# Two decoder layers with cross-attention and a top-two expert feed-forward

A Trainium2 kernel in Tile, and a series of changes to it. Each change is traced through the code, then its result is given.

The kernel runs eight batches of 256 tokens through attention, then routes each token to two of eight experts. `scatter` copies each token's row into `xs` once per chosen expert, and `x_rows` stores the residual into the first half of `ys[SLOTS:, :]`, while the second half is filled with zeros. 15 early tiles and 24 late tiles of 128 slots load expert weights on the SP queue, run both matrix products, and accumulate into `ys` by indirect DMA from GpSimd: a token's first expert into the first half, its second into the second half. The accumulates share the no-dependence group "outputs", because no two of them touch one row; the `x_rows` stores of batches from `EARLY` on join it too, and all other accesses of `ys` keep their tracked dependences. At the end `y` and `y2` load the two halves, identity matmuls add them in PSUM, and a layer norm writes the output.

## The inputs

The reference program's inputs, by name, type and shape:

~~~text
x: float32 [8, 256, 256]
ctx_1024: float32 [8, 256, 256]
L0_xattn_mmha_wq: float32 [256, 256]
L0_xattn_mmha_wq_b: float32 [256]
L0_xattn_mmha_wk: float32 [256, 256]
L0_xattn_mmha_wk_b: float32 [256]
L0_xattn_mmha_wv: float32 [256, 256]
L0_xattn_mmha_wv_b: float32 [256]
L0_xattn_mmha_wo: float32 [256, 256]
L0_xattn_mmha_wo_b: float32 [256]
L0_xattn_mha_wq: float32 [256, 256]
L0_xattn_mha_wq_b: float32 [256]
L0_xattn_mha_wk: float32 [256, 256]
L0_xattn_mha_wk_b: float32 [256]
L0_xattn_mha_wv: float32 [256, 256]
L0_xattn_mha_wv_b: float32 [256]
L0_xattn_mha_wo: float32 [256, 256]
L0_xattn_mha_wo_b: float32 [256]
L0_xattn_ln1_g: float32 [256]
L0_xattn_ln1_b: float32 [256]
L0_xattn_ln2_g: float32 [256]
L0_xattn_ln2_b: float32 [256]
L0_xattn_ln3_g: float32 [256]
L0_xattn_ln3_b: float32 [256]
L0_xattn_ffn_w1: float32 [256, 1024]
L0_xattn_ffn_b1: float32 [1024]
L0_xattn_ffn_w2: float32 [1024, 256]
L0_xattn_ffn_b2: float32 [256]
L1_xattn_sa_wq: float32 [256, 256]
L1_xattn_sa_bq: float32 [256]
L1_xattn_sa_wk: float32 [256, 256]
L1_xattn_sa_bk: float32 [256]
L1_xattn_sa_wv: float32 [256, 256]
L1_xattn_sa_bv: float32 [256]
L1_xattn_sa_wo: float32 [256, 256]
L1_xattn_sa_bo: float32 [256]
L1_xattn_ca_wq: float32 [256, 256]
L1_xattn_ca_bq: float32 [256]
L1_xattn_ca_wk: float32 [256, 256]
L1_xattn_ca_bk: float32 [256]
L1_xattn_ca_wv: float32 [256, 256]
L1_xattn_ca_bv: float32 [256]
L1_xattn_ca_wo: float32 [256, 256]
L1_xattn_ca_bo: float32 [256]
L1_xattn_ln1_g: float32 [256]
L1_xattn_ln1_b: float32 [256]
L1_xattn_ln2_g: float32 [256]
L1_xattn_ln2_b: float32 [256]
L1_xattn_ln3_g: float32 [256]
L1_xattn_ln3_b: float32 [256]
L1_xattn_router_w: float32 [256, 8]
L1_xattn_router_b: float32 [8]
L1_xattn_e_w1: float32 [8, 256, 1024]
L1_xattn_e_b1: float32 [8, 1024]
L1_xattn_e_w2: float32 [8, 1024, 256]
L1_xattn_e_b2: float32 [8, 256]
~~~

## The kernel

This version passes the check below. Parts that the changes do not touch are left out, as marked.

~~~python
from contextlib import ExitStack
import concourse.bass as bass
import concourse.tile as tile
from concourse import mybir
from concourse.bass import ts
from concourse.masks import make_causal_mask, make_identity
from concourse._compat import with_exitstack
FP = mybir.dt.float32
AF = mybir.ActivationFunctionType
ALU = mybir.AluOpType
AX = mybir.AxisListType
PSUM = bass.MemoryType.PSUM
P = 128
B, S, D = 8, 256, 256
H, DK = 16, 16
NT = S // P
NC = D // P
FF = 1024
NF = FF // P
NE = 8
TILES = B * NT
EPS = 1e-5
MASKED = -1e30
ISQ = 0.25
ATTN = [
# ... lines 26 to 30 left out
V_BQ, V_BK, V_BV = (0, 10, 12, 14), (2, 16, 18, 20), (8, 22, 24, 26)
V_LN, V_B1 = (4, 28, 32, 36, 40), 44
V_FIRST, V_ROWS = 10, 52
LNS = ["L0_xattn_ln1", "L0_xattn_ln2", "L0_xattn_ln3", "L1_xattn_ln1", "L1_xattn_ln2"]
SLOTS_OF = dict(
# ... lines 36 to 39 left out
CAP = B * S
SLOTS = 39 * P
MT = SLOTS // P
EARLY = 6
MA = min(15, -(-(EARLY * 2 * S - NE * (P - 1)) // P))
MB = MT - MA
RARE = 3
ROW = D + 2 * NE
CLEAR = 12
EPS_US = 0.02
PAIR_US = 0.3
TURN_US = {"all": 0.1, "rows": 0.21, "columns": 0.145}
TABLE_US = 1.3
STEP = 0.28
class Value:
    def __init__(self, store, name, shape=None, dtype=FP):
        self.store, self.name, self.shape, self.dtype = store, name, shape, dtype
        self.writers, self.readers = [], []
        self.slot = self.tile = None
        self.left, self.free, self.at = 0, 0.0, 0.0
class Piece:
    __slots__ = "engine busy delay emit deps values half kind batch rank then waits ready done".split()
class Plan:
    def __init__(self, stores):
        self.stores = stores
        self.free = {k: [0.0] * n for k, (n, _) in stores.items()}
        self.pieces = []
        self.batch = 0
        self.under_way = None
    def put(self, value, slot, at):
        value.slot, value.free, value.at = slot, at, at
        self.free[value.store][slot] = None
        self.make(value)
        return value
    def make(self, v):
        if v.tile is None:
            v.tile = self.stores[v.store][1](v)
    def add(self, engine, busy, delay, emit, reads=(), writes=(), changes=(), half=None, deps=(), kind=None, rank=None):
        w = Piece()
        w.rank = rank
        w.engine, w.busy, w.delay, w.emit, w.half = engine, busy, delay, emit, half
        w.kind = kind or ("all" if half is None else "rows")
        need = list(deps)
        for v in reads:
            need += v.writers
        for v in changes:
            need += v.writers + v.readers
        for v in writes:
            need += v.readers
        for v in reads:
            v.readers.append(w)
        for v in (*writes, *changes):
            v.writers.append(w)
        w.values = list(dict.fromkeys([*reads, *writes, *changes]))
        if self.under_way is not None:
            w.values.append(self.under_way)
        for v in w.values:
            v.left += 1
        w.deps = list(dict.fromkeys(need))
        w.batch = self.batch
        w.then, w.waits, w.done = [], len(w.deps), None
        w.ready = max((v.at for v in w.values), default=0.0)
        for d in w.deps:
            d.then.append(w)
        self.pieces.append(w)
        return w
    def slots_at(self, pieces):
        need = {}
        for v in dict.fromkeys(v for w in pieces for v in w.values):
# ... lines 109 to 117 left out
    def take(self, w, start, busy):
# ... lines 119 to 129 left out
        for n in w.then:
            n.waits -= 1
            n.ready = max(n.ready, w.done)
            if not n.waits:
                self.open[n.engine].append(n)
        self.open[w.engine].remove(w)
    def order(self):
# ... lines 137 to 141 left out
        for b, pieces in of.items():
            for i, w in enumerate(pieces):
                w.rank = b * STEP + i / len(pieces)
        self.open = {e: [w for w in self.pieces if w.engine == e and not w.waits] for e in engines}
        idle = dict.fromkeys(engines, 0.0)
        kind = table = None
# ... lines 148 to 168 left out
            def rank(c):
                lone = e == "PE" and c[1].half is not None and partner(*c) is None
                return (lone, c[1].rank)
# ... lines 172 to 204 left out
def decoder_layers(ctx: ExitStack, tc: tile.TileContext, a: dict, out: bass.AP):
    nc = tc.nc
    const = ctx.enter_context(tc.tile_pool(name="const", bufs=1))
    def ctile(name, shape):
        return const.tile(shape, FP, name=name, tag=name)
    x_in = a["x"].rearrange("b (t p) d -> b p t d", p=P)
    out_rows = out.rearrange("b s d -> (b s) d")
    ctx_in = a["ctx_1024"].rearrange("b (t p) d -> b p t d", p=P)
    ident = ctile("ident", [P, P])
    make_identity(nc, ident)
    nhalf = ctile("nhalf", [P, NT])
    nc.gpsimd.memset(nhalf, -0.5)
# ... lines 217 to 226 left out
    b1v = ctile("b1v", [P, NF, NE])
    w1_rows = a["L1_xattn_e_w1"].rearrange("e (p c) f -> (e p) (c f)", c=NC)
    w2_rows = a["L1_xattn_e_w2"].rearrange("e (a p j) d -> (e a p) (j d)", p=P, j=2)
    def load_w1(w1, rows):
        nc.sync.dma_start(out=w1.rearrange("p c f -> p (c f)"), in_=w1_rows[rows, :])
    def load_w2(w2, rows):
        nc.sync.dma_start(
            out=w2.rearrange("p (a j) d -> p a (j d)", j=2),
            in_=w2_rows[rows, :].rearrange("(a p) x -> p a x", p=P),
        )
    scatters = []
    xs = tc.dram_tile([NE * CAP + P, ROW], FP, name="xs")
    ys = tc.dram_tile([SLOTS + 2 * B * S, D], FP, name="ys")
    def tb(name, *shape):
        return ctile(name, [P, *shape])
    def tt(o, x, y, op):
        nc.vector.tensor_tensor(o, x, y, op)
    def table_of(name, n):
        return tb("mine" + name, n, NE), const.tile(
            [P, n, 2], mybir.dt.int32, name="regs" + name, tag="regs" + name
        )
    mine_a, regs_a = table_of("_a", MA)
    mine_b, regs_b = table_of("_b", MB)
    taken = tb("taken", NE)
    t_after, t_more = tb("after", max(MA, MB), NE), tb("more", NE, CAP // P)
    t_cum, t_where = tb("cum", NE, NE), tb("where", max(MA, MB), 2)
    begin, end, tiles = tb("begin", NE), tb("end", NE), tb("tiles", NE)
    t_late, t_row, t_gap = (tb(n, max(MA, MB)) for n in ("late", "row", "gap"))
    def slot_table(tokens, early):
        n = MA if early else MB
        mine, regs = (mine_a, regs_a) if early else (mine_b, regs_b)
        after, where = t_after[:, 0:n, :], t_where[:, 0:n, :]
        late, row, gap = t_late[:, 0:n], t_row[:, 0:n], t_gap[:, 0:n]
        no = tile_no[:, 0:n, :]
        def over_n(t):
            return t.unsqueeze(1).to_broadcast([P, n, NE])
        def tiles_of():
            count = tokens().unsqueeze(2).to_broadcast([P, NE, CAP // P])
            tt(t_more, count, steps[1] if early else steps[0], ALU.is_ge if early else ALU.is_gt)
            nc.vector.tensor_reduce(tiles, t_more, AX.X, ALU.add)
            if not early:
                tt(tiles, tiles, taken, ALU.subtract)
            tt(t_cum, upto, tiles.unsqueeze(1).to_broadcast([P, NE, NE]), ALU.mult)
            nc.vector.tensor_reduce(end, t_cum, AX.X, ALU.add)
            tt(begin, end, tiles, ALU.subtract)
# ... lines 272 to 299 left out
    def row_begins(regs, i):
        return nc.sync.value_load(regs[0:1, i, 1:2], min_val=0, max_val=NE * CAP)
    def expert_row(regs, i):
        return nc.sync.value_load(regs[0:1, i, 0:1], min_val=0, max_val=(NE - 1) * P)
    def turn_rows(xp, xg):
        xgc = xg[:, 0:D].rearrange("s (p c) -> s c p", c=NC)
        for c in range(NC):
            nc.tensor.transpose(xp[:, c, :], xgc[:, c, :], ident)
    def biases_of(bsel, b1, mine):
        tt(bsel, b1v, mine.unsqueeze(1).to_broadcast([P, NF, NE]), ALU.mult)
        nc.vector.tensor_reduce(b1, bsel, AX.X, ALU.add)
    def rows_of(sel, gt, to, xg, mine, own):
        tt(
            sel,
            xg[:, D:].rearrange("p (k e) -> p k e", e=NE),
            mine.unsqueeze(1).to_broadcast([P, 2, NE]),
            ALU.mult,
        )
        nc.vector.tensor_reduce(gt, sel, AX.X, ALU.add)
        nc.vector.tensor_scalar(to, gt[:, 1:2], own, None, ALU.max)
    def hidden(hp, half, w1, xT):
        cols = w1.rearrange("p c (a q j) -> p c a j q", q=P, j=2)
        for fi in range(NF // 2):
            f = half * (NF // 2) + fi
            for c in range(NC):
                nc.tensor.matmul(
                    hp[:, fi, :],
                    lhsT=cols[:, c, f // 2, f % 2, :],
                    rhs=xT[:, c, :],
                    start=(c == 0),
                    stop=(c == NC - 1),
                )
    def gelu(h, hp, half, b1):
        for fi in range(NF // 2):
            f = half * (NF // 2) + fi
            nc.scalar.activation(h[:, f, :], hp[:, fi, :], AF.Gelu, bias=b1[:, f : f + 1])
    def outputs(yp, h, w2, part=range(NF)):
        for f in part:
            nc.tensor.matmul(yp, lhsT=h[:, f, :], rhs=w2[:, f, :], start=(f == 0), stop=(f == NF - 1))
    adds, late_rows_of_x = [], []
    def add_rows(to, yo, behind=()):
        ins = nc.gpsimd.indirect_dma_start(
            out=ys[:, :],
            out_offset=bass.IndirectOffsetOnAxis(ap=to, axis=0),
            in_=yo,
            in_offset=None,
            compute_op=ALU.add,
        )
        tc.declare_no_dep(ins.ins, group="outputs", reason="no two slots of tokens share a row")
        tc.add_to_no_dep_group("outputs", ins.ins)
        after_all(ins, behind, "the rows of x that are added to")
        adds.append(ins.ins)
    def after_all(ins, writes, reason):
        for w in writes:
            tc.add_manual_dep(
                ins.ins,
                w.name,
                mybir.DependencyInfo(mybir.DependencyClass.Sync, mybir.DependencyReason.DATA),
                reason=reason,
            )
    def over_tiles(row, n):
        return row.unsqueeze(1).to_broadcast([P, n, D])
    wpool = ctx.enter_context(tc.tile_pool(name="wpool", bufs=1))
    psum = ctx.enter_context(tc.tile_pool(name="psum", bufs=1, space=PSUM))
    def wtile(name, shape, dtype=FP):
        return wpool.tile(shape, dtype, name=name, tag=name)
    def bank_tile(slot, shape, name):
        return psum.tile(shape, FP, name=name, tag=f"bank{slot}")
    aw4 = [wtile(f"aw{n}", [P, 2, 4, NC, D]) for n in range(2)]
    wide = wtile("wide", [P, (SLOTS_OF["m"] + 4 * SLOTS_OF["v"]) * NT * P])
    to_late = wtile("to_late", [P, 10], mybir.dt.uint32)
    def as_expert(n):
        first, second = (aw4[n][:, i].rearrange("p k c d -> p (k c d)") for i in range(2))
        return first.rearrange("p (c f) -> p c f", c=NC), second.rearrange("p (f d) -> p f d", f=NF)
    with ExitStack() as st:
        stage = st.enter_context(tc.tile_pool(name="stage", bufs=1))
        work = st.enter_context(tc.tile_pool(name="work", bufs=1))
        def slot_tile(v):
            return work.tile(v.shape, v.dtype, name=v.name, tag=f"{v.store}{v.slot}")
# ... lines 379 to 382 left out
        def parts(t, n):
            step = t.shape[-1] // n
            return [t[:, k * step : (k + 1) * step] for k in range(n)]
# ... lines 386 to 399 left out
        KB_US = 240.0
        given = {}
        def load(name, kb, rank, emit, value=None, engine="SP", reads=()):
            if value is None:
                value = given[name] = Value("given", name)
            busy = kb / KB_US if engine == "SP" else 0.5
            plan.add(engine, busy, 2.0, emit, reads, [value], rank=rank)
            return value
        nc.gpsimd.memset(warm, 0.0)
        nc.scalar.copy(warm, warm)
        vrows = stage.tile([V_FIRST, P], FP, name="vrows", tag="vrows")
        vrows2 = stage.tile([V_ROWS - V_FIRST, P], FP, name="vrows2", tag="vrows2")
        def vector_rows(at, n, name):
            t, at = (vrows, at) if at < V_FIRST else (vrows2, at - V_FIRST)
            nc.scalar.dma_start(out=t[at : at + n, :], in_=a[name].rearrange("(c p) -> c p", p=P))
        def ln_vectors(i):
            vector_rows(V_LN[i], NC, LNS[i] + "_g")
            vector_rows(V_LN[i] + 2, NC, LNS[i] + "_b")
# ... lines 418 to 454 left out
        def load_weights(i, k, rank):
            name = ATTN[i][dict(q=0, k=2, v=4, o=6)[k]]
            t = aw[i][k] = aw4[i // 2][:, i % 2, "kqvo".index(k)]
            src = a[name].rearrange("(c p) d -> p c d", p=P)
            load(f"w{k}{i}", 256, rank, lambda: nc.sync.dma_start(out=t, in_=src))
        def load_row(pool, name, rank, given_as):
            t = pool.tile([P, D], FP, name="r_" + name, tag="r_" + name)
            src = a[name].partition_broadcast(P)
            load(given_as, 128, rank, lambda: nc.sync.dma_start(out=t, in_=src))
            return t
        def load_x(store, name, src, b, rank):
            v = Value(store, f"{name}_{b}", [P, NT, D])
            return load(None, 256, rank, lambda: nc.sync.dma_start(out=v.tile, in_=src[b]), v)
        def load_bias(i, rank):
            aw[i]["bo"] = load_row(wpool, ATTN[i][7], rank, f"bo{i}")
# ... lines 470 to 504 left out
        erows = stage.tile([4 * NE, 2 * P], FP, name="erows", tag="erows")
# ... lines 506 to 510 left out
        ):
            load("rows", 32, 0.8, lambda t=t, src=src: nc.sync.dma_start(out=t, in_=src), given.get("rows"))
        def fill(dst, row, needs):
            blocks = dst.rearrange("(n p) r -> p n r", p=P)
            n = blocks.shape[1]
            for n0 in range(0, n, CLEAR):
                part = blocks[:, n0 : min(n0 + CLEAR, n), :]
                src = row.unsqueeze(1).to_broadcast(list(part.shape))
                kb = part.shape[1] * P * part.shape[2] * 4 / 1024
                plan.add(
                    "SP",
                    kb / KB_US,
                    2.0,
                    lambda part=part, src=src: nc.sync.dma_start(out=part, in_=src),
                    needs,
                    rank=fill_rank[0],
                )
                fill_rank[0] += 0.02
# ... lines 529 to 541 left out
        def later(us, emit):
            plan.add("POOL", us, 0.1, emit, changes=[routing], rank=0.1)
        def numbers(name, shape, pattern, base=0, mult=0):
            t = const.tile(shape, FP, name=name, tag=name)
            later(
                0.25,
                lambda: nc.gpsimd.iota(
                    t,
                    pattern=pattern,
                    base=base,
                    channel_multiplier=mult,
                    allow_small_or_imprecise_dtypes=True,
                ),
            )
            return t
        def count(name, shape, pattern):
            return numbers(name, [P, *shape], pattern)
        rev = numbers("rev", [P, NE], [[-1, NE]], NE)
        first_slot = numbers("first_slot", [P, NE], [[CAP, NE]])
        out_row = numbers("out_row", [P, TILES, 1], [[P, TILES], [0, 1]], SLOTS, 1)
        own_row = numbers("own_row", [P, MT], [[P, MT]], 0, 1)
        ones = ctile("ones", [P, P])
        later(0.2, lambda: nc.gpsimd.memset(ones, 1.0))
        before = ctile("before", [P, P])
        later(
            0.3,
            lambda: nc.gpsimd.affine_select(
                out=before,
                in_=ones,
                compare_op=ALU.is_ge,
                fill=0.0,
                base=-1,
                pattern=[[1, P]],
                channel_multiplier=-1,
            ),
        )
        empty = stage.tile([P, ROW], FP, name="empty", tag="empty")
        later(0.3, lambda: nc.gpsimd.memset(empty, 0.0))
        fill(xs[:, :], empty, [routing])
        fill(ys[0:SLOTS, :], empty[:, 0:D], [routing])
        fill(ys[SLOTS + B * S :, :], empty[:, 0:D], [routing])
        fill(out_rows, ln_rows[3, "b"], [given["ln3b"]])
        steps = [
            numbers(f"steps{k}", [P, NE, CAP // P], [[0, NE], [P, CAP // P]], k * P)
            for k in range(2)
        ]
        tile_no = count("tile_no", [max(MA, MB), NE], [[1, max(MA, MB)], [0, NE]])
        upto = count("upto", [NE, NE], [[1, NE], [-1, NE]])
        later(0.4, lambda: nc.gpsimd.tensor_scalar(upto, upto, 0.0, None, ALU.is_ge))
        e_row = count("e_row", [NE], [[P, NE]])
        cap_row = count("cap_row", [NE], [[CAP, NE]])
        hot_sum = [const.tile([P, NT + 1, NE], FP, name=f"hs{b}", tag=f"hs{b}") for b in range(B)]
        later(0.1, lambda: nc.gpsimd.memset(hot_sum[0][:, 0, :], 0.0))
        add = plan.add
        def bank(name, *shape):
            return Value("bank", name, [P, *shape])
        def pe(n, emit, reads, writes, columns=256, passes=2, **kw):
            busy = n * passes * columns / 256 * 0.2145
            return add("PE", busy, 0.25, emit, reads, writes, **kw)
        def dve(columns, emit, reads=(), writes=(), changes=(), **kw):
            return add("DVE", 0.07 + columns * 0.00104, 0.15, emit, reads, writes, changes, **kw)
        def act(columns, emit, reads=(), writes=(), changes=(), more=0.0, **kw):
            busy = 0.07 + more + columns * 0.00082
            return add("ACT", busy, 0.2, emit, reads, writes, changes, **kw)
        def pool(columns, emit, reads=(), writes=(), changes=(), **kw):
            busy = 0.1 + columns * 0.00228
            return add("POOL", busy, 0.1, emit, reads, writes, changes, **kw)
        def transposed(x, ln=None):
            ps, xT = bank("tps", NC, S), Value("hT", "hT", [P, NC, S])
            def turn():
                for t in range(NT):
                    for c in range(NC):
                        nc.tensor.transpose(
                            ps.tile[:, c, ts(t, P)], x.tile[:, t, ts(c, P)], ident
                        )
# ... lines 617 to 631 left out
            return xT
        def matmuls(ps, pairs):
            for n, (lhsT, rhs) in enumerate(pairs):
                nc.tensor.matmul(ps, lhsT=lhsT, rhs=rhs, start=(n == 0), stop=(n == len(pairs) - 1))
# ... lines 636 to 690 left out
            def rows(j, s, n):
                return slice(32 * j, 32 * j + (32 if s else n))
            def steps(sc, lhsT, rhs, at):
                def step(s, n):
                    nc.tensor.matmul(
                        sc[n].tile[:, at(s), :], lhsT=lhsT(s, n), rhs=rhs(s, n), start=True, stop=True
                    )
                return [[lambda s=s, n=n: step(s, n) for n in range(2)] for s in range(2)]
# ... lines 699 to 703 left out
                        def lhsT(s, n, half=half, qc=qc):
                            return q[c].tile[rows(2 * half + n, s, DK), s, ts(qc, P)]
                        def rhs(s, n, half=half, keys=keys):
                            return k[c].tile[rows(2 * half + n, s, DK), s, 0:keys]
# ... lines 708 to 743 left out
                def turn():
                    for qc in range(NT):
                        nc.tensor.transpose(ps.tile[:, ts(qc, P)], m[c].tile[:, qc, :], ident)
# ... lines 747 to 760 left out
                        def lhsT(s, n, half=half, kc=kc):
                            return k[c].tile[rows(2 * half + n, s, DK + 1), s, ts(kc, P)]
                        def rhs(s, n, half=half, q0=q0):
                            return q[c].tile[rows(2 * half + n, s, DK + 1), s, q0:S]
# ... lines 765 to 772 left out
                        def exp(n, half=half, kc=kc, q0=q0, sc=sc):
                            nc.scalar.activation(
                                p.tile[:, kc, 2 * half + n, :, q0:S], sc[n].tile, AF.Exp, scale=ISQ
                            )
# ... lines 777 to 834 left out
                def turn_back():
                    for t in range(NT):
                        nc.tensor.transpose(back.tile[:, ts(t, P)], o.tile[:, t, :], ident)
# ... lines 838 to 872 left out
        def turned_vectors(name, rows, at, layers):
            n = rows.shape[0]
            ps, turned = Value("bank", "vps", [P, n]), Value("given", name)
            pe(1, lambda: nc.tensor.transpose(ps.tile, rows, ident[:n, :n]), [given[name]], [ps], P, 1)
            dve(20, lambda: nc.vector.tensor_copy(vT[:, at : at + n], ps.tile), [ps], [turned])
            given[name] = turned
            for i in layers:
                dve(150, lambda i=i: key_biases(i), [turned], [given.setdefault(f"kb{i}", Value("given", f"kb{i}"))])
# ... lines 881 to 890 left out
            def copy():
                for j in range(2):
                    nc.vector.tensor_copy(
                        b1v.rearrange("p (a j) e -> p j e a", j=2)[:, j],
                        ps.tile[:, j, :].rearrange("p (e a) -> p e a", a=4),
                    )
# ... lines 897 to 903 left out
            def widen():
                at = V_BV[i]
                row = vT[:, at : at + NC].unsqueeze(2)
                nc.vector.tensor_copy(wide.tile, row.to_broadcast([P, NC, P]))
# ... lines 908 to 927 left out
        def new_x(name):
            return Value("x", name, [P, NT, D])
        def plus_row(x, row, deps=(), row_is=None):
            xb = Value("xb", "xb", [P, NT, D])
            pool(
# ... lines 933 to 938 left out
            return xb
        def gain_and_bias(hn, v, i, part=slice(None), deps=()):
            gain, bias = ln_rows[i, "g"], ln_rows[i, "b"]
            pool(
# ... lines 943 to 960 left out
            def stats(t):
                nc.vector.bn_stats(st.tile[:, t, 0:6], x.tile[:, t, :])
                nc.vector.bn_aggr(st.tile[:, t, 6:8], st.tile[:, t, 0:6])
# ... lines 964 to 1030 left out
        def route(b, xT, rows):
# ... lines 1032 to 1040 left out
            rt = Value("rt", "rt", [P, NT, 5 * NE + 4 * NE + 9])
            def field(name):
                if name in names:
                    return rt.tile[:, :, NE * names.index(name) : NE * names.index(name) + NE]
                if name in ("hot", "picked"):
                    at = 5 * NE + (name == "picked") * 2 * NE
                    return rt.tile[:, :, at : at + 2 * NE].rearrange("p t (k e) -> p t k e", e=NE)
                at = 9 * NE + ["top", "m0", "m1", "at", "", "g", ""].index(name)
                n = 2 if name in ("at", "g") else 1
                return rt.tile[:, :, at : at + n]
            def wide(t):
                return t.to_broadcast([P, NT, NE])
            def over(t):
                return t.unsqueeze(1).to_broadcast([P, NT, NE])
            def tt(o, x, y, op):
                return dve(
                    16, lambda: nc.vector.tensor_tensor(o(), x(), y(), op), changes=[rt]
                )
            def F(name):
                return lambda: field(name)
            def W(name):
                return lambda: wide(field(name))
            def reduce(o, x, op):
                dve(
                    16, lambda: nc.vector.tensor_reduce(field(o), x(), AX.X, op), changes=[rt]
                )
            def hot(n):
                return lambda: field("hot")[:, :, n, :]
            dve(
# ... lines 1070 to 1115 left out
            def count():
                matmuls(rank.tile, [(before, field("both")), (ones, hs[:, 0:NT, :])])
# ... lines 1118 to 1130 left out
            reduce("at", F("picked"), ALU.add)
            to = Value("to", "to", [P, NT, 2], mybir.dt.uint32)
            dve(16, lambda: nc.vector.tensor_copy(to.tile, field("at")), [rt], [to])
            def g(n):
                return lambda: field("g")[:, :, n : n + 1]
            tt(g(1), F("m1"), F("m0"), ALU.subtract)
            act(16, lambda: nc.scalar.activation(g(1)(), g(1)(), AF.Exp), changes=[rt], kind="exp")
            dve(
                16,
                lambda: nc.vector.tensor_scalar(g(0)(), g(1)(), 1.0, None, ALU.add),
                changes=[rt],
            )
            dve(16, lambda: nc.vector.reciprocal(g(0)(), g(0)()), changes=[rt])
            tt(g(1), g(1), g(0), ALU.mult)
            tt(
                F("picked"),
                F("hot"),
                lambda: field("g").unsqueeze(3).to_broadcast([P, NT, 2, NE]),
                ALU.mult,
            )
            comb = lambda: rows.tile[:, :, D : D + NE]
            row_done = dve(
                16,
                lambda: nc.vector.tensor_tensor(
                    comb(), field("picked")[:, :, 0, :], field("picked")[:, :, 1, :], ALU.add
                ),
                [rt],
                [rows],
            )
            dve(
                16,
                lambda: nc.vector.scalar_tensor_tensor(
                    rows.tile[:, :, D + NE :],
                    field("hot")[:, :, 1, :],
                    float(B * S),
                    wide(out_row[:, b * NT : (b + 1) * NT, :]),
                    ALU.mult,
                    ALU.add,
                ),
                [rt, given["routing"]],
                [rows],
            )
            def scatter(t, n):
                ins = nc.gpsimd.indirect_dma_start(
                    out=xs[:, :],
                    out_offset=bass.IndirectOffsetOnAxis(ap=to.tile[:, t, n : n + 1], axis=0),
                    in_=rows.tile[:, t, :],
                    in_offset=None,
                )
                tc.declare_no_dep(ins.ins, group="rows", reason="no two tokens share a slot")
                tc.add_to_no_dep_group("rows", ins.ins)
                scatters.append(ins.ins)
                nc.gpsimd.memset(between, 0.0)
            for t in range(NT):
                for n in range(2):
                    add("POOL", 1.0, 2.0, lambda t=t, n=n: scatter(t, n), [rows, to], kind="scatter")
            cps = Value("bank", "cT_ps", [NE, NT, P])
            combT = Value("combT", "combT", [NE, NT, P])
            def turn():
                for t in range(NT):
                    nc.tensor.transpose(cps.tile[:, t, :], comb()[:, t, :], ident)
            pe(2, turn, [rows], [cps], P, 1)
            dve(2 * P, lambda: nc.vector.tensor_copy(combT.tile, cps.tile), [cps], [combT])
            ps = bank("b2_ps", NT, D)
            def biases():
                for t in range(NT):
                    matmuls(ps.tile[:, t, :], [(combT.tile[:, t, :], eb2)])
            pe(2, biases, [combT], [ps])
            y = Value("y", "y", [P, NT, D])
            dve(
                NT * D,
                lambda: nc.vector.tensor_tensor(y.tile, ps.tile, rows.tile[:, :, 0:D], ALU.add),
                [ps, rows],
                [y],
            )
            to_y = ys[SLOTS + b * S : SLOTS + (b + 1) * S, :].rearrange("(t p) d -> p t d", p=P)
            def x_rows():
                ins = nc.sync.dma_start(out=to_y, in_=y.tile)
                if b >= EARLY:
                    tc.declare_no_dep(ins.ins, group="outputs", reason="no early tile has a row of these")
                    tc.add_to_no_dep_group("outputs", ins.ins)
                    late_rows_of_x.append(ins.ins)
            add("SP", 0.1, 3.0, x_rows, [y], kind="x rows")
            return row_done
        turned_vectors("first rows", vrows, 0, [0])
        routed = []
        table = {}
        def count_tiles(b, last, early):
            ps = bank("n_ps", NE)
            hs = hot_sum[b][:, NT, :]
            pe(
                1,
                lambda: nc.tensor.matmul(ps.tile, lhsT=ones, rhs=hs, start=True, stop=True),
                [given["routing"]],
                [ps],
                16,
                deps=routed,
            )
            last = [last, *table.values()]
            for us, part in slot_table(lambda: ps.tile, early):
                last = [add("DVE", us, 0.1, part, [ps], deps=last)]
            table[early] = last[0]
        def early_tile(i):
            rank = 10.0 + i
            xg, xT = Value("xin", "e_xg", [P, ROW]), Value("cin", "e_xT", [P, NC, P])
            w1, w2, h = Value("ew1", "e_w1"), Value("ew2", "e_w2"), Value("eh", "e_h")
            sm, to = Value("es", "e_small", [P, 90]), Value("to", "e_to", [P, 1], mybir.dt.uint32)
            yo = Value("y", "e_yo", [P, D])
            needs = [table[True]]
            def load_rows():
                ins = nc.sync.dma_start(out=xg.tile, in_=xs[bass.ds(row_begins(regs_a, i), P), :])
                tc.declare_no_dep(ins.ins, group="rows", reason="an early tile's rows are all there")
                tc.add_to_no_dep_group("rows", ins.ins)
                if i == 0:
                    after_all(ins, scatters, "rows of the early batches")
# ... lines 1246 to 1248 left out
                def load_weight(load=load, w=w, scale=scale):
                    load(w.tile, bass.ds(expert_row(regs_a, i) * scale, scale * P))
# ... lines 1251 to 1253 left out
            dve(D, lambda: nc.vector.tensor_copy(xT.tile, xp.tile), [xp], [xT], rank=-1.0)
            def field(a, *shape):
                n = 1
                for k in shape:
                    n *= k
                t = sm.tile[:, a : a + n]
                return t.rearrange("p (a b) -> p a b", b=shape[-1]) if len(shape) > 1 else t
# ... lines 1261 to 1282 left out
            for half in range(2):
                add(
# ... lines 1285 to 1289 left out
                    [h],
                    kind="gelu",
                    rank=rank,
                )
            yp = bank("e_yp", D)
            for half in range(2):
                part = range(half * NF // 2, (half + 1) * NF // 2)
                pe(
                    NF // 2,
                    lambda part=part: outputs(yp.tile, h.tile, w2.tile, part),
                    [h, w2],
                    [yp] if half == 0 else [],
                    changes=[yp] if half else [],
                    rank=rank,
                )
            dve(
                D,
                lambda: nc.vector.tensor_scalar(yo.tile, yp.tile, gt()[:, 0:1], None, ALU.mult),
                [yp, sm],
                [yo],
                rank=-1.0,
            )
            def add_out():
                add_rows(to.tile, yo.tile)
                nc.gpsimd.memset(between, 0.0)
            add("POOL", 1.6, 4.0, add_out, [yo, to], deps=[w for w in plan.pieces if w.kind == "x rows" and w.batch < EARLY], rank=rank)
        early_loads = []
        for b in range(B):
            plan.batch, plan.under_way = b, None
            x, cin = xs_of[b], cs_of[b]
            plan.under_way = Value("batch", "")
            for i in range(2):
                hT = transposed(normal(x), i)
                if i:
                    if b == 0:
                        turned_vectors("vectors", vrows2, V_FIRST, (1, 2, 3))
                    cps, cT = bank("c_ps", NC, S), Value("cT", "cT", [P, NC, S])
                    def turn(cin=cin, cps=cps):
                        for t in range(NT):
                            for c in range(NC):
                                nc.tensor.transpose(
                                    cps.tile[:, c, ts(t, P)], cin.tile[:, t, ts(c, P)], ident
                                )
                    pe(4, turn, [cin], [cps], P, 1)
# ... lines 1334 to 1358 left out
            if b == EARLY - 1:
                early_scatters = [w for w in plan.pieces if w.kind == "scatter"]
                count_tiles(b, last, True)
            if b == B - 1:
                count_tiles(b, last, False)
        plan.under_way = None
        for i in range(MA):
            early_tile(i)
        with tc.manual_schedule():
            plan.issue()
    fin = ctx.enter_context(tc.tile_pool(name="fin", bufs=2))
    late = ctx.enter_context(tc.tile_pool(name="late", bufs=1))
    sets = [as_expert(1), as_expert(0), (f1, f2)]
    sets.append((late.tile([P, NC, FF], FP, name="w1", tag="w1"), late.tile([P, NF, D], FP, name="w2", tag="w2")))
    at = [0]
    def kept(n, *shape):
        width = 1
        for k in shape:
            width *= k
        tiles = [wide[:, at[0] + k * width : at[0] + (k + 1) * width] for k in range(n)]
        at[0] += n * width
        if len(shape) > 1:
            tiles = [t.rearrange("p (a b) -> p a b", b=shape[-1]) for t in tiles]
        return tiles
    hidden_of = kept(1, NF, P)
    hidden_of += [late.tile([P, NF, P], FP, name=f"h{n}", tag=f"h{n}") for n in range(2)]
    rows_at, turned = kept(4, ROW), kept(4, NC, P)
    bsels, b1s, sels, gts = (kept(6, *shape) for shape in ((NF, NE), (NF,), (2, NE), (2,)))
    def fin_tiles(name, *shape):
        return [fin.tile([P, QT, *shape], FP, name=name, tag=name, bufs=NQ) for _ in range(NQ)]
    QT, NQ = 4, TILES // 4
    HT = QT // 2
    y, y2, o = fin_tiles("y_fin", D), fin_tiles("y2_fin", D), fin_tiles("o_fin", D)
    st, mv, rs = fin_tiles("f_st", 6), fin_tiles("f_mv", 2), fin_tiles("f_rs", 2)
    banks = [0, 0, 0]
    def bank_of(kind, shape, name):
        first, n = ((0, 2), (2, 4), (6, 2))[kind]
        banks[kind] += 1
        return bank_tile(first + banks[kind] % n, shape, name)
    def fetch(i):
        er, sr = expert_row(regs_b, i), row_begins(regs_b, i)
        w1, w2 = sets[i % len(sets)]
        load_w1(w1, bass.ds(er, P))
        xg = rows_at[i % 4]
        ins = nc.sync.dma_start(out=xg, in_=xs[bass.ds(sr, P), :])
        if i == 0:
            after_all(ins, scatters, "rows of all tokens")
        load_w2(w2, bass.ds(er * 4, 4 * P))
        xp = bank_of(0, [P, NC, P], "xp")
        turn_rows(xp, xg)
        xT = turned[i % 4]
        nc.vector.tensor_copy(xT, xp)
        bsel, b1, sel, gt, to = bsels[i % 6], b1s[i % 6], sels[i % 6], gts[i % 6], to_late[:, i % 10 : i % 10 + 1]
        biases_of(bsel, b1, mine_b[:, i, :])
        rows_of(sel, gt, to, xg, mine_b[:, i, :], own_row[:, i : i + 1])
        return w1, w2, xT, b1, gt, to, hidden_of[i % 3]
    def first(t):
        w1, w2, xT, b1, gt, to, h = t
        for half in range(2):
            hp = bank_of(1, [P, NF // 2, P], "hp")
            hidden(hp, half, w1, xT)
            gelu(h, hp, half, b1)
    def second(t):
        w1, w2, xT, b1, gt, to, h = t
        yp = bank_of(2, [P, D], "yp")
        outputs(yp, h, w2)
        yo = late.tile([P, D], FP, name="yo", tag="yo", bufs=6)
        nc.vector.tensor_scalar(yo, yp, gt[:, 0:1], None, ALU.mult)
        add_rows(to, yo, late_rows_of_x)
    def in_turn(tiles):
        with tc.manual_schedule(engines={mybir.EngineType.PE, mybir.EngineType.SP}):
            ahead = [fetch(tiles[0])]
            last = None
            for n, i in enumerate(tiles):
                t = ahead.pop(0)
                first(t)
                for m in (1, 2):
                    if n + m < len(tiles) and len(ahead) < m:
                        ahead.append(fetch(tiles[n + m]))
                if last is not None:
                    second(last)
                last = t
            second(last)
    in_turn(range(MB - RARE))
    begins = nc.values_load(regs_b[0:1, MB - RARE, 1:2], min_val=0, max_val=NE * CAP)
    with tc.If(begins < NE * CAP):
        in_turn(range(MB - RARE, MB))
    def rows_by_four(t):
        return t.rearrange("(q p t) d -> q p t d", p=P, t=QT)
    ys_rows = [rows_by_four(ys[SLOTS + n * B * S : SLOTS + (n + 1) * B * S, :]) for n in range(2)]
    out_by_four = rows_by_four(out_rows)
    halves = [slice(0, HT), slice(HT, QT)]
    sums = {}
    def both(q):
        for n in range(2):
            ps = sums[q, n] = bank_tile(2 * q + n, [P, HT, D], "both")
            for t in range(HT):
                pairs = [(ident, x[q][:, HT * n + t, :]) for x in (y, y2)]
                for k, (lhsT, rhs) in enumerate(pairs):
                    nc.tensor.matmul(ps[:, t, :], lhsT=lhsT, rhs=rhs, start=(k == 0), stop=(k == 1))
    def row(q, t):
        return sums[q, t // HT][:, t % HT, :]
    def stats(q, tiles):
        for t in tiles:
            nc.vector.bn_stats(st[q][:, t, :], row(q, t))
    def measure(q):
        for t in range(QT):
            nc.vector.bn_aggr(mv[q][:, t, :], st[q][:, t, :])
        nc.vector.tensor_scalar(rs[q][:, :, 0], mv[q][:, :, 1], EPS, None, ALU.add)
        nc.gpsimd.tensor_tensor(rs[q][:, :, 0], rs[q][:, :, 0], nhalf4, ALU.pow)
    def normal_of(q):
        nc.vector.scalar_tensor_tensor(
            rs[q][:, :, 1], mv[q][:, :, 0], -1.0, rs[q][:, :, 0], ALU.mult, ALU.mult
        )
        for t in range(QT):
            nc.scalar.activation(
                o[q][:, t, :],
                row(q, t),
                AF.Identity,
                bias=rs[q][:, t, 1:2],
                scale=rs[q][:, t, 0:1],
            )
    def gain(q, part):
        t = o[q][:, part, :]
        to = out_by_four[q][:, part, :]
        tt(t, t, over_tiles(ln_rows[3, "g"], HT), ALU.mult)
        if q < last:
            nc.gpsimd.dma_start(out=to, in_=t, accum_op=ALU.add)
        else:
            tt(t, t, over_tiles(ln_rows[3, "b"], HT), ALU.add)
            nc.sync.dma_start(out=to, in_=t)
    for q in range(NQ):
        for queue, t, src in ((nc.sync, y, ys_rows[0]), (nc.scalar, y2, ys_rows[1])):
            for n, part in enumerate(halves if q == 0 else [slice(0, QT)]):
                ins = queue.dma_start(out=t[q][:, part, :], in_=src[q][:, part, :])
                if q == 0 and n == 0:
                    after_all(ins, adds, "rows of all experts")
    last = NQ - 1
    with tc.manual_schedule():
        for q in range(NQ):
            both(q)
        stats(0, range(QT))
        measure(0)
        for q in range(NQ):
            if q < last:
                stats(q + 1, range(QT - 1))
            normal_of(q)
            if q < last:
                stats(q + 1, [QT - 1])
                measure(q + 1)
            for part in halves:
                gain(q, part)
def kernel(**inputs):
    import numpy as _np
    import concourse.bacc as _bacc
    from concourse.bass_utils import run_bass_kernel_spmd as _run
    nc = _bacc.Bacc("TRN2", target_bir_lowering=False, num_devices=1)
    arrays, args = {}, {}
    for name, value in inputs.items():
        v = _np.ascontiguousarray(value)
        arrays[f"in_{name}"] = v
        args[name] = nc.dram_tensor(
            f"in_{name}", v.shape, mybir.dt.from_np(v.dtype), kind="ExternalInput"
        ).ap()
    out = nc.dram_tensor("out_0", (B, S, D), FP, kind="ExternalOutput").ap()
# ... lines 1524 to 1528 left out
~~~

## The check

Each version is built for the chip and then run in the instruction-level simulator with its race detector on. The run must end, and the outputs must be finite and agree with the reference within bounds. A version can fail by a data race (a PSUM bank conflict among them), a semaphore race, a deadlock, NaN or inf, wrong values, a read of memory that it has not written, or a refusal by the build. The simulator fills memory that was never written with NaN and refuses most reads of bytes that still belong to an earlier tile. Tile gives a tile its slot at its first write; tiles of one tag take their slots in the order in which the code first writes them, while other ready work may be reordered; a deadlock over slots is found when the kernel is built.

## Change 1, to the kernel above

~~~diff
--- before.py
+++ after.py
@@ -1445,19 +1445,11 @@
         in_turn(range(MB - RARE, MB))
     def rows_by_four(t):
         return t.rearrange("(q p t) d -> q p t d", p=P, t=QT)
-    ys_rows = [rows_by_four(ys[SLOTS + n * B * S : SLOTS + (n + 1) * B * S, :]) for n in range(2)]
+    ys_rows = rows_by_four(ys[SLOTS:, :])
     out_by_four = rows_by_four(out_rows)
     halves = [slice(0, HT), slice(HT, QT)]
-    sums = {}
-    def both(q):
-        for n in range(2):
-            ps = sums[q, n] = bank_tile(2 * q + n, [P, HT, D], "both")
-            for t in range(HT):
-                pairs = [(ident, x[q][:, HT * n + t, :]) for x in (y, y2)]
-                for k, (lhsT, rhs) in enumerate(pairs):
-                    nc.tensor.matmul(ps[:, t, :], lhsT=lhsT, rhs=rhs, start=(k == 0), stop=(k == 1))
     def row(q, t):
-        return sums[q, t // HT][:, t % HT, :]
+        return y[q][:, t, :]
     def stats(q, tiles):
         for t in tiles:
             nc.vector.bn_stats(st[q][:, t, :], row(q, t))
@@ -1487,16 +1479,16 @@
         else:
             tt(t, t, over_tiles(ln_rows[3, "b"], HT), ALU.add)
             nc.sync.dma_start(out=to, in_=t)
+    n = 0
     for q in range(NQ):
-        for queue, t, src in ((nc.sync, y, ys_rows[0]), (nc.scalar, y2, ys_rows[1])):
-            for n, part in enumerate(halves if q == 0 else [slice(0, QT)]):
-                ins = queue.dma_start(out=t[q][:, part, :], in_=src[q][:, part, :])
-                if q == 0 and n == 0:
-                    after_all(ins, adds, "rows of all experts")
+        for part in halves if q in (0, NQ - 1) else [slice(0, QT)]:
+            queue = (nc.sync, nc.scalar)[n % 2]
+            ins = queue.dma_start(out=y[q][:, part, :], in_=ys_rows[q][:, part, :])
+            if n < 2:
+                after_all(ins, adds, "rows of all experts")
+            n += 1
     last = NQ - 1
     with tc.manual_schedule():
-        for q in range(NQ):
-            both(q)
         stats(0, range(QT))
         measure(0)
         for q in range(NQ):
~~~

The change loads `y` straight from `ys_rows`, now one view of `ys[SLOTS:, :]`, and drops the `y2` loads and the `both` matmuls, so that `row` returns a slice of `y`. Two things are to be checked: whether the rows of `ys` that reach `y[q]` hold everything added for each token, and whether every load into `y`, including those without `after_all`, runs after all of `adds`.

The operation with `float(B * S)` gives each token the row `out_row` for every expert but its second choice, whose row is 2048 higher. `rows_of` picks that number and `add_rows` accumulates there. Rows `SLOTS` to `SLOTS + 2047` thus hold the `x_rows` store plus the first expert, and rows `SLOTS + 2048` to `SLOTS + 4095` hold the second expert. `ys[SLOTS:, :]` has 4096 rows, and `p=P, t=QT` makes blocks of 128 × 4 = 512 rows, so the view has eight blocks. `NQ` is 16 // 4 = 4, and `for q in range(NQ)` loads blocks 0 to 3, which are the first 2048 rows alone.

The six loads alternate between `nc.sync` and `nc.scalar`, and `if n < 2:` adds explicit edges to the first on each. None calls `declare_no_dep`, so each keeps its tracked dependence on the accumulates, whose `out=ys[:, :]` covers its rows. The order holds.

`row` now returns only `y[q][:, t, :]`, so the final norm runs over sums that lack every token's second expert, and the output is wrong.

Verdict: it gives wrong values.

Result: the version gave wrong values.

~~~text
output 0 (8, 256, 256): relative error 8.106e-02 (under 2e-2 is asked for); farthest at (5, 0, 47): -0.8994125723838806 for -0.3747046887874603
~~~

## Change 2, to the kernel above

~~~diff
--- before.py
+++ after.py
@@ -1424,7 +1424,7 @@
         outputs(yp, h, w2)
         yo = late.tile([P, D], FP, name="yo", tag="yo", bufs=6)
         nc.vector.tensor_scalar(yo, yp, gt[:, 0:1], None, ALU.mult)
-        add_rows(to, yo, late_rows_of_x)
+        add_rows(to, yo)
     def in_turn(tiles):
         with tc.manual_schedule(engines={mybir.EngineType.PE, mybir.EngineType.SP}):
             ahead = [fetch(tiles[0])]
~~~

The change makes `second` call `add_rows(to, yo)` without `late_rows_of_x`, so that `behind` is empty for the late tiles as well. Two things are to be checked: whether each late accumulate into `ys` runs after the `x_rows` store of the rows it adds to, and whether the final loads of `ys` into `y` run after the `x_rows` stores of batches from `EARLY` on.

The late stores are `nc.sync.dma_start(out=to_y, in_=y.tile)` for batches 6 and 7, written inside `plan.issue()`. Both sides have 128 as slowest dimension, so each store runs on 16 engines of the SP queue. Late tiles are fetched afterwards in the code on that queue, and `load_w2` also has 128 on both sides, hence the same 16 engines. `outputs(yp, h, w2)` waits for all 16 increments of that load, `yo` is computed from `yp`, and `add_rows` reads `yo`.

The Trainium skill's page "DMA: Bandwidth & Descriptors" states that an engine's increment lands only after every earlier write from that engine. With the stores ahead of it on the queue, sixteen increments for `w2` therefore mean that both stores have landed on every engine before a late accumulate is issued. The tiles under `tc.If` go through the same `in_turn`.

The final loads call no `declare_no_dep`. Those from `ys_rows[0]` read the rows that `to_y` wrote, so the tracked dependence on the late stores remains, and the first load on each queue also waits for `adds`.

Verdict: it passes the check.

Result: the version passed the check.

## Change 3, to the kernel above

~~~diff
--- before.py
+++ after.py
@@ -347,7 +347,6 @@
         )
         tc.declare_no_dep(ins.ins, group="outputs", reason="no two slots of tokens share a row")
         tc.add_to_no_dep_group("outputs", ins.ins)
-        after_all(ins, behind, "the rows of x that are added to")
         adds.append(ins.ins)
     def after_all(ins, writes, reason):
         for w in writes:
~~~

The change removes from `add_rows` the `after_all` call over `behind`, so that the argument `late_rows_of_x` is still passed but no longer used. Two things are to be checked: whether early accumulates into `ys` run after the `x_rows` stores of batches below `EARLY`, and whether late accumulates run after the `x_rows` stores collected in `late_rows_of_x`.

Early tiles call `add_rows(to.tile, yo.tile)`, where `behind` is the default `()`, so the removed line looped over nothing for them. Their piece has `deps=[w for w in plan.pieces if w.kind == "x rows" and w.batch < EARLY]`, which places it after those stores in the code. A store with `b < EARLY` skips the branch that joins "outputs", so it stays an ordinary writer of `ys`, and the accumulate on `ys[:, :]` keeps its tracked wait on it.

Late accumulates and the two stores of batches 6 and 7 are both in "outputs", so their order must come from elsewhere. Each store spreads 128 partitions over the 16 SDMA engines of the SP queue. Each late tile's `load_w2` follows in the code on the same queue, with the same 16 engines, and its product passes from `yp` to `yo` to `add_rows`.

By the Trainium skill's page "DMA: Bandwidth & Descriptors", an increment lands only after all earlier writes of its engine. With the stores ahead of it on the queue, the full 16 for `w2`, which `outputs` needs, cover both stores on all engines, so every late accumulate finds its rows of x in place.

Verdict: it passes the check.

Result: the version passed the check.

## Change 4, to the kernel above

~~~diff
--- before.py
+++ after.py
@@ -1159,15 +1159,10 @@
             )
             dve(
                 16,
-                lambda: nc.vector.scalar_tensor_tensor(
-                    rows.tile[:, :, D + NE :],
-                    field("hot")[:, :, 1, :],
-                    float(B * S),
-                    wide(out_row[:, b * NT : (b + 1) * NT, :]),
-                    ALU.mult,
-                    ALU.add,
+                lambda: nc.vector.tensor_copy(
+                    rows.tile[:, :, D + NE :], wide(out_row[:, b * NT : (b + 1) * NT, :])
                 ),
-                [rt, given["routing"]],
+                [given["routing"]],
                 [rows],
             )
             def scatter(t, n):
@@ -1207,9 +1202,8 @@
             def x_rows():
                 ins = nc.sync.dma_start(out=to_y, in_=y.tile)
                 if b >= EARLY:
-                    tc.declare_no_dep(ins.ins, group="outputs", reason="no early tile has a row of these")
-                    tc.add_to_no_dep_group("outputs", ins.ins)
-                    late_rows_of_x.append(ins.ins)
+                    tc.declare_no_dep(ins.ins, group="early adds", reason="no early tile has a row of these")
+                    tc.add_to_no_dep_group("late x", ins.ins)
             add("SP", 0.1, 3.0, x_rows, [y], kind="x rows")
             return row_done
         turned_vectors("first rows", vrows, 0, [0])
~~~

The change gives both experts of a token the same row number from `out_row`, and moves the late `x_rows` stores to groups "early adds" and "late x", leaving `late_rows_of_x` empty. Two things are to be checked: whether late accumulates run after the `x_rows` stores of their rows, and whether two accumulates in group "outputs" that share a row of `ys` run one after the other.

The late `x_rows` stores now join "late x" and declare no dependence on "early adds". `add_rows` still declares its own against "outputs" only. `late_rows_of_x` is empty, so `after_all` over `behind` adds nothing, but the accumulate on `ys[:, :]` overlaps `to_y` and the store is outside its group. The tracked dependence orders each late accumulate after those stores.

`out_row` is `SLOTS` plus the token number, and `wide` repeats it over all experts, so both experts' tiles of a token carry the same row to `add_rows`. The accumulates are all in "outputs" and untracked against each other. In `second` each waits for its own `yo` and `to`; with `bufs=6` the reuse of `yo` orders tiles six apart and no closer. The 24 late tiles average at most three per expert, so tokens of neighbouring experts fall within that distance.

Two late accumulates are then in flight on one row of `ys`. The later one reads its destination without waiting for the earlier one's semaphore, and on different SDMA engines nothing else orders them. This is a race.

Verdict: it fails with a data race.

Result: the version failed with a data race.

~~~text
RaceCondition: Single-core race (core 0)
READ(ys_79) without proper synchronization with prior op WRITE(ys_79) that updates DMASW7_49 to 96, but this READ only waited on DMASW7_49 >= 80. Both are SDMA packets (numbered per (queue, engine) ring, over the whole run, in the order their producers registered them): prior is packet #47 on SWDGE queue 0 (qPoolDynamic) engine 7; current is packet #49 on SWDGE queue 0 (qPoolDynamic) engine 1: different SDMA engines of one queue, and nothing but a waited semaphore orders packets across engines. Remedy: wait the earlier DMA's semaphore before issuing the later one, or keep every packet of one d [cut]
[cut]
~~~

## Change 5, to the kernel above

~~~diff
--- before.py
+++ after.py
@@ -579,7 +579,6 @@
         later(0.3, lambda: nc.gpsimd.memset(empty, 0.0))
         fill(xs[:, :], empty, [routing])
         fill(ys[0:SLOTS, :], empty[:, 0:D], [routing])
-        fill(ys[SLOTS + B * S :, :], empty[:, 0:D], [routing])
         fill(out_rows, ln_rows[3, "b"], [given["ln3b"]])
         steps = [
             numbers(f"steps{k}", [P, NE, CAP // P], [[0, NE], [P, CAP // P]], k * P)
~~~

The change removes the `fill` that stores zeros from `empty` into `ys[SLOTS + B * S :, :]`, and leaves the other three fills as they are. Two things are to be checked: whether the fills that remain still land before the accumulates into the rows they cover, and whether every row of `ys` from `SLOTS + B * S` on is written before `add_rows` accumulates into it and `y2` loads it.

The fills left are those of `xs[:, :]`, `ys[0:SLOTS, :]` and `out_rows`. The one of `ys` takes `empty` and is in no group, while `add_rows` writes `out=ys[:, :]` and declares independence from "outputs" only. The tracked dependence therefore keeps that fill before every accumulate into rows 0 to `SLOTS - 1`. The lines for `xs` and `out_rows` are untouched.

Rows from `SLOTS + B * S` on had one plain writer, the removed fill. `x_rows` stores to `ys[SLOTS + b * S : SLOTS + (b + 1) * S, :]`, which for eight batches ends at `SLOTS + 2048`, the row where the second half begins. What still reaches the second half is `add_rows` with `compute_op=ALU.add`, since the second choice's row is `out_row` plus 2048. An accumulate reads its destination before writing it, so the unwritten NaN plus a finite output stays NaN in all 2048 rows.

`y2` is loaded from `ys_rows[1]`, exactly these rows. Its first load for `q == 0` covers 128 × 2 × 256 elements of `ys`, and every one of them is NaN.

Verdict: it produces NaN or inf.

Result: the version produced NaN or inf.

~~~text
NonfiniteError: ys_79 has 65536 nan elements, 100%
~~~
